# A change to a kernel

A Trainium2 kernel in raw Bass. Each change is traced through the code before it is run; then its result is given, and at the end why.

## The inputs

From the reference program:

~~~python
kernel_name = 'mk_seq_postln_d2_jaxref_r8_f1b02a'
~~~

The reference program's inputs, by name, type and shape:

~~~text
L0_attn_x: float32 [4, 1024, 128]
L0_attn_mask: int32 [4, 256]
L0_attn_Wq: float32 [128, 128]
L0_attn_bq: float32 [128]
L0_attn_Wk: float32 [128, 128]
L0_attn_bk: float32 [128]
L0_attn_Wv: float32 [128, 128]
L0_attn_bv: float32 [128]
L0_attn_Wo: float32 [128, 128]
L0_attn_bo: float32 [128]
L0_ffn_Wq: float32 [128, 2560]
L0_ffn_Wkv: float32 [128, 5120]
L0_ffn_Ws: float32 [128, 40]
L0_ffn_Wd: float32 [128, 40]
L0_ffn_Wo: float32 [64, 640]
L1_attn_Wq: float32 [128, 128]
L1_attn_bq: float32 [128]
L1_attn_Wk: float32 [128, 128]
L1_attn_bk: float32 [128]
L1_attn_Wv: float32 [128, 128]
L1_attn_bv: float32 [128]
L1_attn_Wo: float32 [128, 128]
L1_attn_bo: float32 [128]
L1_ffn_w_r: float32 [128, 1]
L1_ffn_b_r: float32 [1]
L1_ffn_W1: float32 [128, 512]
L1_ffn_b1: float32 [512]
L1_ffn_W2: float32 [512, 128]
L1_ffn_b2: float32 [128]
~~~

## The kernel

This version passes the check below. Parts that the changes do not touch are left out, as marked.

~~~python
import concourse.bass as bass
from concourse import mybir
from contextlib import ExitStack, nullcontext
F32 = mybir.dt.float32
F32R = mybir.dt.float32r
BF16 = mybir.dt.bfloat16
I32 = mybir.dt.int32
ALU = mybir.AluOpType
ACT = mybir.ActivationFunctionType
AX = mybir.AxisListType
P = 128
B, T, D = 4, 1024, 128
NT = T // P
# ... lines 14 to 35 left out
    for half in range(2):
# ... lines 37 to 54 left out
    for half in range(2):
# ... lines 56 to 111 left out
def linear_thirds(nc, x_dram, out, ps, ident, I, place, signals):
    ctx = ExitStack()
    with ctx:
# ... lines 115 to 136 left out
        share_rdy, vals_rdy, xb_rdy, moments, newton, normed, norm_steps = map(sem, ("share", "vals", "xb", "moments", "newton", "normed", "norm_steps"))
# ... lines 138 to 184 left out
        def _(pool):
# ... lines 186 to 205 left out
            def scaled_scan(b, j):
# ... lines 207 to 210 left out
                elif s >= 3:
# ... lines 212 to 221 left out
        def _(act):
            nc.scalar.preload_act_table(ACT.Exp)
            def piece(n, kind, b, half):
# ... lines 225 to 230 left out
                elif kind in ("q", "k"):
# ... lines 232 to 239 left out
                elif kind == "turn_share":
                    nc.scalar.copy(share_rows[:, cols], bank[0:H, :]).then_inc(used_act, 1)
                elif kind == "spread":
# ... lines 243 to 259 left out
        def _(pe):
            def piece(n, kind, b, half):
# ... lines 262 to 269 left out
                elif kind in ("q", "k"):
# ... lines 271 to 274 left out
                elif kind == "den":
# ... lines 276 to 278 left out
                elif kind == "turn_share":
                    pe.wait_ge(share_rdy, 2 * b + 2)
# ... lines 281 to 283 left out
                elif kind == "spread":
                    pe.wait_ge(*reads(index["turn_share", b, half]))
                    last = nc.tensor.matmul(bank, spread[:, :], share_rows[:, half * HALF:(half + 1) * HALF], start=True, stop=True)
                elif kind == "project":
# ... lines 288 to 328 left out
        def _(dve):
# ... lines 330 to 356 left out
            def shares(b):
# ... lines 358 to 363 left out
                nc.vector.reciprocal(share[:, :], den[:, :]).then_inc(share_rdy, 2)
# ... lines 365 to 428 left out
def switch_attention(nc, x, out, ps, ident, I, place, signals, past, with_max, flag, tag):
    NH, E, DH, TOP = 8, 5, 64, 3
    ED = E * DH
    U = 2 * NT
    HD2 = DH // 2
    HALF_W = 3 * HD2 * E
    NG = 2 * NH
    HALVES = ((0, HALF), (HALF, T))
    ctx = ExitStack()
    with ctx:
        sb = lambda name, shape, dt=F32: ctx.enter_context(nc.sbuf_tensor(tag + name, shape, dt))
        sem = signals.names(tag)
        w = sb("w", [P, 2, 2, 2, HALF_W], F32R)
        raw_w = sb("raw_w", [P, 2, HALF_W])
        wg = sb("wg", [P, NG * E])
        wo = sb("wo", [P, 3, D])
        ones = sb("ones", [P, P])
        xT = sb("xT", [P, T])
        xh, xl = sb("xh", [P, 2, T], F32R), sb("xl", [P, 2, T], F32R)
        gate = sb("gate", [P, NT, NG * E])
        g15 = sb("g15", [P, 2, NT, NH, 3, E])
        beats = sb("beats", [P, NT * NG, E, E], BF16)
        mask = sb("mask", [P, NT * NG, E])
        picked = sb("picked", [P, 2, NT, NH * E])
        gated = sb("gated", [P, 2, 2, HALF_W])
        tok = sb("tok", [P, 4, 3, NT, DH])
        kk = sb("kk", [P, 2, 2, HALF])
        qq = sb("qq", [P, 2, HALF])
        probs = sb("probs", [P, 4, T])
        psum = sb("psum", [P, 2, T])
        acc = sb("acc", [P, HALF])
        o = sb("o", [P, NT, DH])
        sums = o[:, 0:4, :].rearrange("p t d -> p (t d)")
        share, z = sb("share", [P, NT, E, DH]), sb("z", [P, 2, NT, E, DH])
        zT = sb("zT", [P, 3, HALF])
        yT = zT[:, 0, :]
        y = xT[:, :].rearrange("p (t c) -> p t c", t=NT)
        stats, mv, rs, tmp = sb("stats", [P, NT, 6]), sb("mv", [P, NT, 2]), sb("rs", [P, NT]), sb("tmp", [P, 2, NT])
        shift = sb("shift", [P, NT])
        recips, good, total = sb("recips", [P, B * NH * NT]), sb("good", [P, 1]), sb("total", [1, 1])
        ok = share[:, :, :, :].rearrange("p t e d -> p (t e d)")[:, 0:B * NH * NT]
        judged = sem("judged")
        if with_max:
            mx, neg_max = sb("mx", [P, NT]), sb("neg_max", [1, T])
            max_ps, max_rdy, neg_ps, neg_rdy = map(sem, ("max_ps", "max", "neg_ps", "neg"))
        w_in, wo_in, clear = sem("w_in"), sem("wo_in"), sem("clear")
        raw_in = sem("raw_in")
        w_high, w_low = sem("w_high"), sem("w_low")
        xT_ps, xT_sb, x_high, x_low, gate_ps, gate_exp = map(sem, ("xT_ps", "xT_sb", "x_high", "x_low", "gate_ps", "gate_exp"))
        proj_ps, mult, tok_rdy = map(sem, ("proj_ps", "mult", "tok_rdy"))
        turn_ps, sides_rdy = map(sem, ("turn_ps", "sides"))
        score_ps, exp_rdy, pv_done, psum_rdy = map(sem, ("score_ps", "exp", "pv", "psum_rdy"))
        sum_sb, sumT_ps = map(sem, ("sum_sb", "sumT_ps"))
        acc_sb, sum_ps, recip_rdy, accT_ps, o_rdy = map(sem, ("acc_sb", "sum_ps", "recip_rdy", "accT_ps", "o_rdy"))
        share_rdy, zT_ps, zT_sb, y_rdy, steps = map(sem, ("share_rdy", "zT_ps", "zT_sb", "y_rdy", "steps"))
        z_rdy = [sem("z_rdy0"), sem("z_rdy1")]
        norm_steps = sem("norm_steps")
        moments, newton, normed, z_last = map(sem, ("moments", "newton", "normed", "z_last"))
        proj_b = [ps[:, 0, :], ps[:, 1, :], ps[:, 6, :], ps[:, 7, :]]
        turn_b, acc_b = ps[:, 2, :], ps[:, 3, :]
        last_b = [ps[:, 2 + k, :] for k in range(6)] + [ps[:, k, :] for k in range(4)]
        sum_b = ps[:, 1, 0:2 * P]
        score_b = [ps[:, i:i + 2, :].rearrange("p a n -> p (a n)") for i in (4, 6)]
        MULT0, TOK0, EXP0, PV0, PSUM0, SUM0 = 2, 2, 2, 4, NT - 1, 2
# ... lines 493 to 498 stand in the diff
        Z_COPIES = 8
        WAYS = len(proj_b)
        def picked_of(b, h):
            return picked[:, b % 2, :, h * E:(h + 1) * E]
        def batches(eng, body):
            for b in range(B):
                body(b, b == 0, b == B - 1)
        def run_periods(eng, period):
            def batch(b, first, last):
                for h in range(NH):
                    period(b * NH + h, b, h, h % 2,
                           before=(b - 1, NH - 1) if h == 0 else (b, h - 1),
                           ahead=(h + 2) % NH,
                           start=first and h == 0,
                           has_next=not (last and h == NH - 1),
                           projecting=not (last and h >= NH - 2),
                           splitting=not (last and h + 3 >= NH),
                           slots=slots_of(b, h, first, last),
                           norm_last=not first,
                           gates_next=not last)
            batches(eng, batch)
        def last_z(half):
            return probs[:, 2 * half:2 * half + 2, :].rearrange("p a n -> p (a n)")[:, 0:3 * HALF].rearrange("p (k n) -> p k n", k=3)
        def last_y(half):
            return psum[:, half, 0:HALF]
        SLOTS = ("2A", "2B", "3A", "3B")
        def slots_of(b, h, first, last):
            if h == 0 and not last:
                return {slot: ("prepare", b + 1, k) for k, slot in enumerate(SLOTS)}
            if 1 <= h <= 3 and not first:
                return {slot: ("out", b - 1, k) for slot, k in zip(SLOTS, range(4 * (h - 1), min(4 * h, OUT_STEPS)))}
            return {}
        def copies_before(b, k):
            return Z_COPIES * b + k - k // 5
        block = ctx.enter_context(place)
        @block.sync
        def _(sp):
            sp.dma_start(wg[:, 0:NH * E], I["L0_ffn_Ws"]).then_inc(w_in, 16)
            sp.dma_start(wg[:, NH * E:], I["L0_ffn_Wd"]).then_inc(w_in, 16)
            def weights(n, h):
                if n:
                    sp.wait_ge(w_low, n)
                sp.dma_start(raw_w[:, :, :], I["L0_ffn_W"][h]).then_inc(raw_in, 16)
            for n in range(2):
                weights(n, n)
            for e in range(E):
                at = DH * (e % 2)
                sp.dma_start(wo[at:at + DH, e // 2, :], I["L0_ffn_Wo"][:, e * D:(e + 1) * D]).then_inc(wo_in, 16)
            weights(2, 2)
            def batch(b, first, last):
                for h in range(NH):
                    if not (last and h + 3 >= NH):
                        weights(b * NH + h + 3, (h + 3) % NH)
            batches(sp, batch)
        @block.gpsimd
        def _(pool):
            if past is not None:
                past.clear(pool)
            pool.sem_inc(psum_rdy, PSUM0)
            for half in range(2):
                pool.sem_inc(z_rdy[half], Z0)
            nc.gpsimd.memset(ones[:, :], 1.0).then_inc(clear, 1)
            nc.gpsimd.memset(beats[:, :, :, :], 0.0).then_inc(clear, 1)
            def low_weights(n, par):
                pool.wait_ge(w_high, n + 1)
                nc.gpsimd.tensor_tensor(w[:, par, 1, :, :], raw_w[:, :, :], w[:, par, 0, :, :].bitcast(F32), ALU.subtract).then_inc(w_low, 1)
            def add_probs(n, par, i):
                pool.wait_ge(exp_rdy, EXP0 + NT * n + i + 1)
                if i == 1:
                    pool.wait_ge(sum_ps, SUM0 + n - 1)
                    prev = probs[:, 0, :]
                else:
                    pool.wait_ge(psum_rdy, PSUM0 + (NT - 1) * n + i - 1)
                    prev = psum[:, par, :]
                nc.gpsimd.tensor_tensor(psum[:, par, :], prev, probs[:, i % 4, :], ALU.add).then_inc(psum_rdy, 1)
            def add_share(half, n, b, h):
                pool.wait_ge(share_rdy, SHARE0 + SHARES * n + SHARES // 2 * (half + 1))
                if h == 0:
                    pool.sem_inc(z_rdy[half], 1)
                    return
                pool.wait_ge(z_rdy[half], Z0 + n)
                some = slice(half * (NT // 2), (half + 1) * (NT // 2))
                zf, sf = (a.rearrange("p t e d -> p (t e d)") for a in (z[:, b % 2, some, :, :], share[:, some, :, :]))
                nc.gpsimd.tensor_tensor(zf, zf, sf, ALU.add).then_inc(z_rdy[half], 1)
            def period(n, b, h, par, before, ahead, start, has_next, projecting, splitting, slots, norm_last, gates_next):
                for i in range(1, NT):
# ... lines 585 to 595 stand in the diff
                st = Steps(pool, newton, NEWTON_STEPS * b)
                var, half_step = tmp[:, 0, :], tmp[:, 1, :]
                for _ in range(3):
                    st.link(nc.gpsimd.tensor_tensor(half_step, rs[:, :], rs[:, :], ALU.mult))
                    st.link(nc.gpsimd.tensor_tensor(half_step, half_step, var, ALU.mult))
                    st.link(nc.gpsimd.tensor_scalar(half_step, half_step, -0.5, 1.5, ALU.mult, ALU.add))
                    st.link(nc.gpsimd.tensor_tensor(rs[:, :], half_step, rs[:, :], ALU.mult))
                st.link(nc.gpsimd.tensor_tensor(shift[:, :], mv[:, :, 0], rs[:, :], ALU.mult))
                st.done(nc.gpsimd.tensor_scalar(shift[:, :], shift[:, :], -1.0, None, ALU.mult))
                assert st.n == NEWTON_STEPS, st.n
# ... lines 606 to 612 stand in the diff
            act.sem_inc(exp_rdy, EXP0)
            act.sem_inc(acc_sb, ACC0)
            act.sem_inc(share_rdy, SHARE0)
            def high_weights(n, par):
                act.wait_ge(raw_in, 16 * (n + 1))
                if not (isinstance(n, int) and n < 2):
                    act.wait_ge(proj_ps, U * (n - 1))
                nc.scalar.copy(w[:, par, 0, :, :], raw_w[:, :, :]).then_inc(w_high, 1)
            def turned_x(b, r):
                act.wait_ge(xT_ps, 2 * b + r + 1)
                if r == 0 and not (isinstance(b, int) and b == 0):
                    act.wait_ge(x_low, 2 * b)
                    act.wait_ge(normed, NT * max(b - 2, 0))
                lo, hi = HALVES[r]
                nc.scalar.copy(xT[:, lo:hi], turn_b).then_inc(xT_sb, 1)
            def gate_exps(b, r):
                act.wait_ge(gate_ps, 2 * b + r + 1)
                if not (isinstance(b, int) and b == 0):
                    act.wait_ge(steps, GATE_STEPS * b)
                nc.scalar.activation(gate[:, 4 * r:4 * r + 4, :], turn_b[:, 0:4 * NG * E].rearrange("p (t c) -> p t c", t=4), ACT.Exp, scale=-1.0).then_inc(gate_exp, 1)
            def split_x(b):
                act.wait_ge(xT_sb, 2 * b + 2)
                if b >= 2:
                    act.wait_ge(proj_ps, U * NH * (b - 1))
                for lo, hi in HALVES:
                    nc.scalar.copy(xh[:, b % 2, lo:hi], xT[:, lo:hi]).then_inc(x_high, 1)
            def copy_keys(n, par):
                act.wait_ge(turn_ps, 2 * n + 1)
                nc.scalar.copy(kk[:, par, 0, :], turn_b).then_inc(sides_rdy, 1)
                nc.scalar.copy(kk[0:DH, par, 1, :], turn_b[DH:P, :]).then_inc(sides_rdy, 1)
                nc.scalar.copy(kk[DH:P, par, 1, :], turn_b[0:DH, :]).then_inc(sides_rdy, 1)
            def copy_queries(n, par):
                act.wait_ge(turn_ps, 2 * n + 2)
                nc.scalar.copy(qq[:, par, :], turn_b).then_inc(sides_rdy, 1)
            def copy_acc(n):
                act.wait_ge(pv_done, PV0 + NT * (n + 1))
                act.wait_ge(accT_ps, ACCT0 + n)
                nc.scalar.copy(acc[:, :], acc_b).then_inc(acc_sb, 1)
            def gated_share(n, b, h, ts):
                if ts[0] == 0:
                    act.wait_ge(o_rdy, O0 + n + 1)
                    if h == 0:
                        act.wait_ge(zT_ps, ZT0 + OUT_STEPS * max(b - 1, 0))
                if ts[0] % 4 == 0:
                    act.wait_ge(z_rdy[ts[0] // 4], Z0 + n)
                for t in ts:
                    dst = z[:, b % 2, t, :, :] if h == 0 else share[:, t, :, :]
                    for e in range(E):
                        nc.scalar.activation(dst[:, e, :], o[:, t, :], ACT.Copy, scale=picked[:, b % 2, t, h * E + e:h * E + e + 1]).then_inc(share_rdy, 1)
# ... lines 662 to 667 stand in the diff
                for t in range(NT):
                    nc.scalar.activation(out[:, b * NT + t, :], y[:, t, :], ACT.Identity, bias=shift[:, t:t + 1], scale=rs[:, t:t + 1]).then_inc(normed, 1)
            def copy_out(b, k):
                if k % 5 == 4:
                    return
                act.wait_ge(zT_ps, ZT0 + OUT_STEPS * b + k + 1)
                if k % 5 == 3:
                    nc.scalar.copy(yT, turn_b).then_inc(zT_sb, 1)
                else:
                    n_rows = min(P, ED - k % 5 * P)
                    nc.scalar.copy(zT[0:n_rows, k % 5, :], turn_b[0:n_rows, :]).then_inc(zT_sb, 1)
            def probabilities(n, i):
                act.wait_ge(score_ps, NT * n + i + 1)
                act.wait_ge(pv_done, PV0 + NT * n + i - 3)
                act.wait_ge(psum_rdy, PSUM0 + (NT - 1) * n + (max(i - 4, 1) if i >= 4 else i - 3))
                nc.scalar.activation(probs[:, i % 4, :], score_b[i % 2], ACT.Exp).then_inc(exp_rdy, 1)
            def copy_slot(slots, name):
                if name in slots:
                    kind, b, k = slots[name]
                    if kind == "out":
                        copy_out(b, k)
                    elif k < 2:
                        turned_x(b, k)
                    else:
                        gate_exps(b, k - 2)
            def period(n, b, h, par, before, ahead, start, has_next, projecting, splitting, slots, norm_last, gates_next):
                for p in range(NT // 2):
                    if p == 0 and has_next:
                        copy_keys(n + 1, 1 - par)
                    if p >= 2:
# ... lines 698 to 704 stand in the diff
                        copy_sums(n - 1)
                    if p == 0 and has_next:
                        copy_queries(n + 1, 1 - par)
                    if p == 0 and h == 1 and gates_next:
                        split_x(b + 1)
                    if p == 1 and h == 7 and norm_last:
                        finish_norm(b - 1)
                    if p == 1 and splitting:
                        high_weights(n + 3, 1 - par)
                    if p >= 2:
                        copy_slot(slots, f"{p}B")
            for r in range(2):
                turned_x(0, r)
            for r in range(2):
                gate_exps(0, r)
            split_x(0)
            for n in range(2):
                high_weights(n, n)
            high_weights(2, 0)
            copy_keys(0, 0)
            copy_queries(0, 0)
            run_periods(act, period)
            last_n = B * NH - 1
            copy_acc(last_n)
            copy_sums(last_n)
            for k in range(6):
                act.wait_ge(zT_ps, ZT0 + OUT_STEPS * (B - 1) + k + 1)
                n_rows = min(P, ED - k % 3 * P)
                nc.scalar.copy(last_z(k // 3)[0:n_rows, k % 3, :], last_b[k][0:n_rows, :]).then_inc(zT_sb, 1)
            for half in range(2):
                act.wait_ge(zT_ps, ZT0 + OUT_STEPS * (B - 1) + 7 + half)
                nc.scalar.copy(last_y(half), last_b[6 + half]).then_inc(zT_sb, 1)
        @block.tensor
        def _(pe):
            pe.sem_inc(pv_done, PV0)
            pe.sem_inc(sum_ps, SUM0)
            pe.sem_inc(sumT_ps, SUMT0)
            pe.sem_inc(accT_ps, ACCT0)
            pe.sem_inc(zT_ps, ZT0)
            def prepare(b, k):
                r = k % 2
                if k == 2:
                    pe.wait_ge(xT_sb, 2 * b + 2)
                    pe.wait_ge(w_in, 16 * 2)
                for j in range(4):
                    t = 4 * r + j
                    if k < 2:
                        last = nc.tensor.transpose(turn_b[:, j * P:(j + 1) * P], x[:, b * NT + t, :], ident[:, :])
                    else:
                        last = nc.tensor.matmul(turn_b[:, j * NG * E:(j + 1) * NG * E], xT[:, t * P:(t + 1) * P], wg[:, :], start=True, stop=True)
                last.then_inc(xT_ps if k < 2 else gate_ps, 1)
            def prepared(b, k):
                pe.wait_ge(xT_sb if k < 2 else gate_exp, 2 * b + k % 2 + 1)
            def project(n, par, t, x_of, new_x):
                if t == 0:
                    pe.wait_ge(w_low, n + 1)
                if t % 4 == 0 and new_x:
                    pe.wait_ge(x_low, 2 * x_of + t // 4 + 1)
                for j in range(2):
                    u = 2 * t + j
                    pe.wait_ge(mult, MULT0 + max(U * n + u - WAYS + 1, 0))
# ... lines 766 to 784 left out
            def scores(n, par, i, has_next):
                if i == 0:
                    pe.wait_ge(sides_rdy, SIDES * (n + 1))
                if i % 2 or i == 0 and with_max:
                    pe.wait_ge(mult, MULT0 + min(U * (n + 2) + 4 * (i // 2 + 1), U * B * NH))
# ... lines 790 to 793 left out
                for side, (lo, hi) in enumerate(HALVES):
                    rows = slice(DH * side, DH * side + DH)
# ... lines 796 to 800 left out
            def query_max(n, par, has_next):
                pe.wait_ge(exp_rdy, EXP0 + NT * n)
                for qt in range(NT):
                    if qt >= 2:
                        pe.wait_ge(max_rdy, NT * n + qt - 1)
                    rows = slice(DH * (qt // 4), DH * (qt // 4) + DH)
# ... lines 807 to 819 left out
            def products(n, par, i):
# ... lines 821 to 823 left out
                for half, (lo, hi) in enumerate(HALVES):
                    last = nc.tensor.matmul(acc_b[DH * half:DH * half + DH, :], tok[:, n % 4, 2, i, :], probs[:, i % 4, lo:hi], start=(i == 0), stop=(i == NT - 1))
                last.then_inc(pv_done, 1)
            def sum_probs(n, par):
                pe.wait_ge(psum_rdy, PSUM0 + (NT - 1) * (n + 1))
                pe.wait_ge(mult, MULT0 + min(U * (n + 3) + 4, U * B * NH))
# ... lines 830 to 843 left out
            def project_out_step(b, k):
                half, kind = k // 5, k % 5
                if k == 0:
                    for part in range(2):
                        pe.wait_ge(z_rdy[part], Z0 + NH * (b + 1))
                if kind < 3:
                    n_rows = min(P, ED - kind * P)
# ... lines 851 to 853 left out
                elif kind == 3:
                    pe.wait_ge(wo_in, 16 * E)
                    for c in range(3):
                        n_rows = min(P, ED - c * P)
# ... lines 858 to 866 left out
            def slot(slots, name, n):
                if name in slots:
# ... lines 869 to 872 left out
                    elif kind == "prepare":
                        prepared(b, k - 1)
                    if kind == "out":
                        out_left(b, k)
                    if kind == "prepare":
                        prepare(b, k)
                    else:
                        project_out_step(b, k)
            def slots_left(n, b, h):
                if h == 1 and b < B - 1:
                    prepared(b + 1, 3)
                if 2 <= h <= 4 and b > 0:
                    out_left(b - 1, min(4 * (h - 1), OUT_STEPS))
            def period(n, b, h, par, before, ahead, start, has_next, projecting, splitting, slots, norm_last, gates_next):
                for p in range(NT // 2):
                    steps = (2 * p, 2 * p + 1)
                    if projecting:
                        for t in steps:
                            project(n + 2, par, t, b + 1 if h >= NH - 2 else b, h == NH - 2)
                    if p == 0 and has_next:
                        slots_left(n, b, h)
                        turn_keys(n + 1)
                    if p == 1 and not start:
                        if has_next:
                            pe.wait_ge(sides_rdy, SIDES * (n + 2))
                        turn_sums(n - 1)
                    if p >= 2:
                        slot(slots, f"{p}A", n)
                    for i in steps:
                        scores(n, par, i, has_next)
                    if p or not start:
                        for i in steps:
                            products(*((n, par, i - 2) if p else (n - 1, 1 - par, NT - 2 + i)))
                    if p == 0 and not start:
                        sum_probs(n - 1, 1 - par)
                    if p == 0 and has_next:
                        turn_queries(n + 1)
                    if p == 1 and not start:
                        turn_acc(n - 1)
                    if p >= 2:
                        slot(slots, f"{p}B", n)
            for k in range(4):
                prepare(0, k)
                prepared(0, k)
            for n in range(2):
                for t in range(NT):
                    project(n, n, t, 0, True)
            pe.wait_ge(clear, 2)
            turn_keys(0)
            turn_queries(0)
            run_periods(pe, period)
            last_n = B * NH - 1
            for i in (NT - 2, NT - 1):
                products(last_n, last_n % 2, i)
            sum_probs(last_n, last_n % 2)
            turn_sums(last_n)
            turn_acc(last_n)
            pe.wait_ge(o_rdy, O0 + B * NH)
            pe.wait_ge(mult, MULT0 + U * B * NH)
            pe.wait_ge(exp_rdy, EXP0 + NT * B * NH)
            pe.wait_ge(wo_in, 16 * E)
            for k in range(6):
# ... lines 935 to 941 stand in the diff
                last.then_inc(zT_ps, 1)
            for half in range(2):
                pe.wait_ge(zT_sb, Z_COPIES * (B - 1) + 3 * half + 3)
                if half == 0 and not with_max:
                    turn_counts(nc, pe, judged, good, ident, last_b[2][0:1, 0:P])
                for c in range(3):
                    n_rows = min(P, ED - c * P)
                    last = nc.tensor.matmul(last_b[6 + half], wo[0:n_rows, c, :], last_z(half)[0:n_rows, c, :], start=(c == 0), stop=(c == 2))
                last.then_inc(zT_ps, 1)
            for half in range(2):
                pe.wait_ge(zT_sb, Z_COPIES * (B - 1) + 7 + half)
                for j in range(4):
                    last = nc.tensor.transpose(last_b[8 + half][:, j * P:(j + 1) * P], last_y(half)[:, j * P:(j + 1) * P], ident[:, :])
                last.then_inc(zT_ps, 1)
        @block.vector
        def _(dve):
            dve.sem_inc(mult, MULT0)
            dve.sem_inc(tok_rdy, TOK0)
            dve.sem_inc(o_rdy, O0)
            def split_x(b):
                for r, (lo, hi) in enumerate(HALVES):
                    dve.wait_ge(x_high, 2 * b + r + 1)
                    nc.vector.tensor_tensor(xl[:, b % 2, lo:hi], xT[:, lo:hi], xh[:, b % 2, lo:hi].bitcast(F32), ALU.subtract).then_inc(x_low, 1)
            def gate_parts(b):
                st = Steps(dve, steps, GATE_STEPS * b)
                dve.wait_ge(gate_exp, 2 * b + 2)
                gb = gate[:, :, :]
                st.done(nc.vector.tensor_scalar(gb, gb, 1.0, None, ALU.add))
                yield
                st.settle_apart()
                for t in range(0, NT, 2):
                    st.done(nc.vector.reciprocal(gb[:, t:t + 2, :], gb[:, t:t + 2, :]))
                    yield
                st.settle()
                g = gb.rearrange("p t (g e) -> p (t g) e", e=E)
                for e in range(E):
                    for lo, hi, op in ((0, e, ALU.is_ge), (e + 1, E, ALU.is_gt)):
                        if lo < hi:
                            st.done(nc.vector.tensor_tensor(beats[:, :, e, lo:hi], g[:, :, lo:hi], g[:, :, e:e + 1].broadcast_to([P, NT * NG, hi - lo]), op))
                            yield
                st.settle()
                for c in range(0, NT * NG, NT * NG // 4):
                    some = slice(c, c + NT * NG // 4)
                    st.done(nc.vector.reduce_sum(mask[:, some, :], beats[:, some, :, :], AX.X))
                    yield
                st.settle()
                st.done(nc.vector.tensor_scalar(mask[:, :, :], mask[:, :, :], float(TOP), None, ALU.is_lt))
                yield
                st.settle()
                m = mask[:, :, :].rearrange("p (t s g) e -> p t s (g e)", t=NT, s=2)
                if b >= 2:
                    dve.wait_ge(share_rdy, SHARE0 + SHARES * NH * (b - 1))
                st.done(nc.vector.tensor_copy(picked[:, b % 2, :, :], m[:, :, 1, :]))
                yield
                by_head = lambda a: a.rearrange("p t (h e) -> p t h e", e=E)
                gs, gd = by_head(gb[:, :, 0:NH * E]), by_head(gb[:, :, NH * E:])
                laid = g15[:, b % 2, :, :, :, :]
                for j in (1, 2):
                    st.done(nc.vector.tensor_tensor(laid[:, :, :, j, :], gs, by_head(m[:, :, 0, :]), ALU.mult))
                    yield
                st.done(nc.vector.scalar_tensor_tensor(laid[:, :, :, 0, :], gd, float(DH) ** -0.5, by_head(m[:, :, 1, :]), ALU.mult, ALU.mult))
                st.settle()
                assert st.n == GATE_STEPS, st.n
            def gate_part(n, b, h, t, j):
                if j == 0:
                    dve.wait_ge(tok_rdy, TOK0 + NT * n + t - 1)
                u = 2 * t + j
                dve.wait_ge(proj_ps, U * n + u + 1)
                g = g15[:, b % 2, t, h, :, :]
                shape = lambda a: a.rearrange("p (j d e) -> p j d e", j=3, e=E)
                nc.vector.tensor_tensor(shape(gated[:, t % 2, j, :]), shape(proj_b[u % WAYS][:, 0:HALF_W]),
                                        g.unsqueeze(2).broadcast_to([P, 3, HD2, E]), ALU.mult).then_inc(mult, 1)
            def sum_experts(n, t):
                dve.wait_ge(mult, MULT0 + U * n + 2 * t + 2)
                if t == 0:
                    dve.wait_ge(pv_done, PV0 + NT * max(n - 3, 0))
                nc.vector.tensor_reduce(tok[:, n % 4, :, t, :].rearrange("p j (f d) -> p f j d", f=2), gated[:, t % 2, :, :].rearrange("p f (j d e) -> p f j d e", j=3, e=E), AX.X, ALU.add).then_inc(tok_rdy, 1)
            def reciprocals(n):
                dve.wait_ge(sumT_ps, SUMT0 + n + 1)
                nc.vector.reciprocal(recips[:, bass.ds(n * NT, NT)].rearrange("p (j m) -> p j m", j=4), turn_b[:, 0:2 * P].rearrange("p (m j c) -> p j m c", m=2, j=4)[:, :, :, 0]).then_inc(recip_rdy, 1)
            def add_residual(b, half):
                dve.wait_ge(zT_ps, ZT0 + OUT_STEPS * b + 5 * half + 5)
                if half == 0:
                    dve.wait_ge(normed, NT * b)
                some = slice(4 * half, 4 * half + 4)
                nc.vector.tensor_tensor(y[:, some, :], turn_b.rearrange("p (t c) -> p t c", t=4), x[:, b * NT + 4 * half:b * NT + 4 * half + 4, :], ALU.add).then_inc(y_rdy, 1)
            def finish_slot(slots, name):
                if name in slots:
                    kind, b, k = slots[name]
                    if kind == "out" and k % 5 == 4:
                        add_residual(b, k // 5)
# ... lines 1033 to 1039 stand in the diff
                dve.wait_ge(y_rdy, 2 * b + 2)
                if b:
                    dve.wait_ge(newton, NEWTON_STEPS * b)
                    dve.wait_ge(normed, NT * b)
                st = Steps(dve, moments, MOMENT_STEPS * b)
                for half in range(2):
                    for t in range(4 * half, 4 * half + 4):
                        st.done(nc.vector.bn_stats(stats[:, t, :], y[:, t, :]))
                    yield
                st.settle()
                for t in range(NT):
                    st.done(nc.vector.bn_aggr(mv[:, t, :], stats[:, t, :]))
                yield
                st.settle()
                st.link(nc.vector.tensor_scalar(tmp[:, 0, :], mv[:, :, 1], LN_EPS, None, ALU.add))
# ... lines 1055 to 1066 stand in the diff
                dve.wait_ge(normed, NT * b)
                dve.wait_ge(newton, NEWTON_STEPS * b)
                for half in range(2):
                    dve.wait_ge(zT_ps, ZT0 + OUT_STEPS * b + 9 + half)
                    some = slice(4 * half, 4 * half + 4)
                    nc.vector.tensor_tensor(y[:, some, :], last_b[8 + half].rearrange("p (t c) -> p t c", t=4), x[:, b * NT + 4 * half:b * NT + 4 * half + 4, :], ALU.add).then_inc(y_rdy, 1)
                dve.wait_ge(y_rdy, 2 * b + 2)
                st = Steps(dve, norm_steps)
                layer_norm(nc, st, y, out[:, b * NT:(b + 1) * NT, :], stats, mv, rs, tmp)
                st.settle()
            def max_rows(n):
                for qt in range(NT):
                    dve.wait_ge(max_ps, NT * n + qt + 1)
                    nc.vector.reduce_max(mx[:, qt:qt + 1], score_b[qt % 2], AX.X).then_inc(max_rdy, 1)
                for half, (lo, hi) in enumerate(HALVES):
                    dve.wait_ge(neg_ps, 2 * n + half + 1)
                    nc.vector.tensor_scalar(neg_max[:, lo:hi], turn_b[0:1, :], -1.0, None, ALU.mult).then_inc(neg_rdy, 1)
            def period(n, b, h, par, before, ahead, start, has_next, projecting, splitting, slots, norm_last, gates_next):
                if gates_next and h == 1:
                    waiting["gates"] = gate_parts(b + 1)
                if norm_last and h == 4:
                    waiting["norm"] = moment_parts(b - 1)
                for p in range(NT // 2):
                    steps = (2 * p, 2 * p + 1)
                    if p == 2 and not start:
                        normalize(n - 1)
                    if projecting:
                        for t in steps:
                            for j in range(2):
                                gate_part(n + 2, b + 1 if h >= NH - 2 else b, ahead, t, j)
                    if p == 0 and with_max:
                        max_rows(n)
                    if p == 1 and not start:
                        reciprocals(n - 1)
                    if p >= 2:
                        finish_slot(slots, f"{p}A")
                        finish_slot(slots, f"{p - 1}B")
                    if projecting:
                        for t in steps:
                            sum_experts(n + 2, t)
                    if gates_next and h == 1 and p == 2:
                        split_x(b + 1)
                    if gates_next and (2 <= h <= 5 or h == 1 and p == 3):
# ... lines 1110 to 1115 stand in the diff
                    for _ in waiting["gates"]:
                        pass
            waiting = {}
            dve.wait_ge(clear, 2)
            split_x(0)
            for _ in gate_parts(0):
                pass
            for n in range(2):
                for t in range(NT):
                    for j in range(2):
                        gate_part(n, 0, n, t, j)
                    sum_experts(n, t)
            run_periods(dve, period)
# ... lines 1129 to 1135 stand in the diff
            last_norm(B - 1)
def rotary_attention(nc, x, out, ps, ident, I, place, signals, tag):
    G = 4
    NG = H // G
    STEPS = G // 2 * NT
    BS = NG * STEPS
    NP = H // 2
    Z_PIECES = [(kind, half) for half in range(2) for kind in ("turn_out", "project_out")]
    X_PIECES = ([("turn_x", 0), ("turn_x", 1)] + [(kind, half) for kinds in (("q", "q_sw"), ("k", "k_sw")) for half in range(2) for kind in kinds]
                + [("v", 0), ("v", 1)])
    NZ, NX = len(Z_PIECES), len(X_PIECES)
    TURN = 4
    Z_AT, NORM_AT, X_AT = 5, 9, 14
    with_max = True
    ctx = ExitStack()
    with ctx:
        sb = lambda name, shape, dt=F32: ctx.enter_context(nc.sbuf_tensor(tag + name, shape, dt))
        sem = signals.names(tag)
        wq, wk, wv, wo, wq_sw, wk_sw = (sb(n, [P, D]) for n in ("wq", "wk", "wv", "wo", "wq_sw", "wk_sw"))
        rows = sb("rows", [1, 6, D])
        b_col = sb("b_col", [P, 4])
        b_all = sb("b_all", [P, 2, D])
        cos, sin = sb("cos", [P, T]), sb("sin", [P, T])
        ones = sb("ones", [1, P])
        xs, xT, xb = sb("xs", [P, NT, D]), sb("xT", [P, T]), sb("xb", [P, NT, D])
        rot, part = sb("rot", [P, HALF]), sb("part", [P, HALF])
        split = sb("split", [P, 4, T], F32R)
        keys = sb("keys", [P, 2, T], F32R)
        qpad = sb("qpad", [P, 2, G, T], F32R)
        v = sb("v", [P, B * NT, D])
        vg = sb("vg", [P, 2, NT, G, 32])
        probs = sb("probs", [P, 2, 2, T])
        acc = sb("acc", [P, 2, HALF])
        ao, aoT = sb("ao", [P, NT, D]), sb("aoT", [P, T])
        y = sb("y", [P, NT, D])
        stats, mv, rs, tmp = sb("stats", [P, NT, 6]), sb("mv", [P, NT, 2]), sb("rs", [P, NT]), sb("tmp", [P, 2, NT])
        recips, ok, good, total = sb("recips", [P, B * H * NT]), sb("ok", [P, B * H * NT]), sb("good", [P, 1]), sb("total", [1, 1])
        judged = sem("judged")
        if with_max:
            mx, neg_max = sb("mx", [P, 2, NT]), sb("neg_max", [1, 2, T])
            max_ps, max_rdy, neg_ps, neg_rdy = map(sem, ("max_ps", "max", "neg_ps", "neg"))
        w_in, swapped, clear, bias_ps, bias_sb = map(sem, ("w_in", "swapped", "clear", "bias_ps", "bias_sb"))
        x_in, filled, used, rope_steps = map(sem, ("x_in", "filled", "used", "rope_steps"))
        xb_rdy, vg_rdy, laid_out, laid_first = map(sem, ("xb_rdy", "vg_rdy", "laid_out", "laid_first"))
        staged = [sem("staged0"), sem("staged1")]
        score_ps, exp_rdy, pv_done, acc_sb, accT_ps, recip_rdy, ao_rdy, norm_steps = map(sem, ("score_ps", "exp", "pv", "acc_sb", "accT_ps", "recip_rdy", "ao_rdy", "norm_steps"))
        score_b = [ps[:, i:i + 2, :].rearrange("p a n -> p (a n)") for i in (0, 2)]
        acc_b = [ps[:, 4, :], ps[:, 5, :]]
        accT_b, piece_b = ps[:, 6, :], ps[:, 7, :]
        W_IN = 16 * 10
        SC, VC = 2 * STEPS, STEPS
        NORM_STEPS = LN_STEPS + 1
        ROPE_STEPS = 2 * 2 * 5
        DMAS = 1 + G
        heads_dram = nc.dram_tensor(tag + "heads", [B, 2, H, 4, HD, T], F32).ap()
        def z_index(b, k):
            return NX + (NZ + NX) * b + k
        def x_index(xb_no, k):
            return k if isinstance(xb_no, int) and xb_no == 0 else z_index(xb_no - 1, NZ + k)
        def bank_of(index):
            early = isinstance(index, int) and index < NX
# ... lines 1197 to 1288 left out
        def _(pe):
# ... lines 1290 to 1300 left out
            def piece(index, kind, half, b):
# ... lines 1302 to 1316 left out
                for j in range(4):
# ... lines 1318 to 1320 left out
                    elif kind == "turn_out":
                        last = nc.tensor.transpose(cols, ao[:, t, :], ident[:, :])
                    elif kind == "v":
                        last = nc.tensor.matmul(cols, xT[:, t * P:(t + 1) * P], wv[:, :], start=True, stop=True)
                    elif kind == "project_out":
# ... lines 1326 to 1386 left out
            def batch(b, first, last):
                at = pieces(b, first, last)
                for i in range(BS):
# ... lines 1390 to 1392 left out
                    elif not first:
# ... lines 1394 to 1404 left out
        def _(dve):
# ... lines 1406 to 1414 left out
            def piece(index, kind, half, b):
# ... lines 1416 to 1421 left out
                elif kind == "turn_out":
                    nc.vector.tensor_copy(aoT[:, cols], bank).then_inc(used, 1)
                elif kind == "v":
                    nc.vector.tensor_tensor(v[:, bass.ds(b * NT + 4 * half, 4), :], tiles, b_all[:, 0, :].unsqueeze(1).broadcast_to([P, 4, D]), ALU.add).then_inc(used, 1)
                elif kind == "project_out":
# ... lines 1427 to 1429 left out
                elif kind in ("q", "k"):
# ... lines 1431 to 1495 left out
def rotary_twos(nc, x, out, ps, ident, I, place, signals, past, ahead, flag, tag):
# ... lines 1497 to 1510 left out
    with ctx:
# ... lines 1512 to 1647 left out
        def _(pe):
            pe.sem_inc(score_ps, ONE + SC)
            pe.sem_inc(pv_done, ONE + STEPS)
            def piece(index, kind, half, b, turned=0):
# ... lines 1652 to 1668 left out
                for j in range(4):
# ... lines 1670 to 1672 left out
                    elif kind == "turn_out":
                        last = nc.tensor.transpose(cols, ao[:, t, :], ident[:, :])
                    elif kind == "v":
                        last = nc.tensor.matmul(cols, xT[:, t * P:(t + 1) * P], wv[:, :], start=True, stop=True)
                    elif kind == "project_out":
# ... lines 1678 to 1739 left out
        def _(dve):
# ... lines 1741 to 1743 left out
            def piece(index, kind, half, b):
# ... lines 1745 to 1752 left out
                elif kind == "turn_out":
                    nc.vector.tensor_copy(aoT[:, cols], bank).then_inc(used, 1)
                elif kind == "v":
                    nc.vector.tensor_tensor(v[:, bass.ds(b * NT + 4 * half, 4), :], tiles, b_all[:, 0, :].unsqueeze(1).broadcast_to([P, 4, D]), ALU.add).then_inc(used, 1)
                elif kind == "project_out":
# ... lines 1758 to 1760 left out
                elif kind in ("q", "k"):
# ... lines 1762 to 2232 left out
~~~

## The check

Each version is built for the chip and then run in the instruction-level simulator with its race detector on. The run must end, and the outputs must be finite and agree with the reference within bounds. A version can fail by a data race, a semaphore race, a deadlock, NaN or inf, wrong values, a read of memory that it has not written, or a refusal by the build. The simulator fills memory that was never written with NaN and refuses most reads of bytes that still belong to an earlier tile.

## Change 1, to the kernel above

~~~diff
--- before.py
+++ after.py
@@ -493,6 +493,7 @@
         ACC0 = ACCT0 = SUMT0 = O0 = SHARE0 = Z0 = ZT0 = 1
         SHARES = NT * E
         SIDES = 4
+        ALONE = B * NH - 3
         MOMENT_STEPS, NEWTON_STEPS = 2 * NT + 2, 14
         GATE_STEPS = 2 + 4 + 2 * (E - 1) + 4 + 1 + 4
         OUT_STEPS = 10
@@ -585,11 +586,11 @@
                     add_probs(n, par, i)
                     if i == 3 and norm_last and h == 6:
                         inverse_roots(b - 1)
-                    if i == 1 and n >= 2:
+                    if i == 1 and 2 <= n < ALONE + 2:
                         add_share(1, n - 2, *((b, h - 2) if h >= 2 else (b - 1, NH - 2 + h)))
                     if i == 5 and splitting:
                         low_weights(n + 3, 1 - par)
-                    if i == 7 and not start:
+                    if i == 7 and not start and n - 1 < ALONE:
                         add_share(0, n - 1, *before)
             def inverse_roots(b):
                 pool.wait_ge(moments, MOMENT_STEPS * (b + 1))
@@ -606,7 +607,6 @@
             for n in range(3):
                 low_weights(n, n % 2)
             run_periods(pool, period)
-            add_share(1, B * NH - 2, B - 1, NH - 2)
         @block.scalar
         def _(act):
             nc.scalar.preload_act_table(ACT.Exp)
@@ -662,6 +662,8 @@
             def copy_sums(n):
                 act.wait_ge(sum_ps, SUM0 + n + 1)
                 act.wait_ge(sumT_ps, SUMT0 + n)
+                if n > ALONE:
+                    act.wait_ge(z_last, SHARES * (n - ALONE))
                 nc.scalar.copy(sums, sum_b).then_inc(sum_sb, 1)
             def finish_norm(b):
                 act.wait_ge(newton, NEWTON_STEPS * (b + 1))
@@ -698,7 +700,7 @@
                         copy_slot(slots, f"{p}A")
                     for i in (2 * p, 2 * p + 1):
                         probabilities(n, i)
-                        if p >= 2 and not start:
+                        if p >= 2 and not start and n - 1 < ALONE:
                             gated_share(n - 1, *before, (2 * i - 8, 2 * i - 7))
                     if p == 0 and not start:
                         copy_acc(n - 1)
@@ -935,7 +937,7 @@
                 half, c = k // 3, k % 3
                 n_rows = min(P, ED - c * P)
                 if c == 0:
-                    pe.wait_ge(z_last, ED // DH * 4 * (half + 1))
+                    pe.wait_ge(z_last, 2 * SHARES + SHARES // 2 * (half + 1))
                 for j in range(4):
                     flat = z[:, (B - 1) % 2, 4 * half + j, :, :].rearrange("p e d -> p (e d)")
                     last = nc.tensor.transpose(last_b[k][0:n_rows, j * P:(j + 1) * P], flat[:, c * P:c * P + n_rows], ident[:, :])
@@ -1033,7 +1035,9 @@
             def normalize(n):
                 dve.wait_ge(accT_ps, ACCT0 + n + 1)
                 dve.wait_ge(recip_rdy, n + 1)
-                dve.wait_ge(share_rdy, SHARE0 + SHARES * n)
+                dve.wait_ge(share_rdy, SHARE0 + SHARES * min(n, ALONE))
+                if n > ALONE:
+                    dve.wait_ge(z_last, SHARES * (n - ALONE))
                 nc.vector.tensor_tensor(o[:, :, :].rearrange("p (j f) d -> p f j d", f=2), turn_b.rearrange("p (j f d) -> p f j d", j=4, f=2),
                                         recips[:, bass.ds(n * NT, NT)].rearrange("p (f j) -> p f j", f=2).unsqueeze(3).broadcast_to([P, 2, 4, DH]), ALU.mult).then_inc(o_rdy, 1)
             def moment_parts(b):
@@ -1055,12 +1059,15 @@
                 st.done(nc.vector.tensor_scalar(rs[:, :].bitcast(I32), tmp[:, 0, :].bitcast(I32), -0.5, float(0x5F3759DF), ALU.mult, ALU.add))
                 assert st.n == MOMENT_STEPS, st.n
                 yield
-            def last_shares(n):
-                for half in range(2):
-                    dve.wait_ge(z_rdy[half], Z0 + n)
+            def last_shares(n, ts):
+                if n > ALONE:
+                    dve.wait_ge(z_last, SHARES * (n - ALONE))
+                elif ts[0] == 0:
+                    for half in range(2):
+                        dve.wait_ge(z_rdy[half], Z0 + n)
                 dve.wait_ge(o_rdy, O0 + n + 1)
                 b, h = n // NH, n % NH
-                for t in range(NT):
+                for t in ts:
                     for e in range(E):
                         nc.vector.scalar_tensor_tensor(z[:, b % 2, t, e, :], o[:, t, :], picked[:, b % 2, t, h * E + e:h * E + e + 1], z[:, b % 2, t, e, :], ALU.mult, ALU.add).then_inc(z_last, 1)
             def last_norm(b):
@@ -1110,6 +1117,8 @@
                         next(waiting["gates"], None)
                         if h < 5:
                             next(waiting["gates"], None)
+                    if p >= 2 and n - 1 >= ALONE:
+                        last_shares(n - 1, range(4 * p - 8, 4 * p - 4))
                     if norm_last and h in (4, 5) and p % 2:
                         next(waiting["norm"])
                 if gates_next and h == 5:
@@ -1129,7 +1138,7 @@
             last_n = B * NH - 1
             reciprocals(last_n)
             normalize(last_n)
-            last_shares(last_n)
+            last_shares(last_n, range(NT))
             if not with_max:
                 count_safe(nc, dve, judged, recips[:, :], ok, good)
                 raise_flag(nc, dve, judged, last_b[2][0:1, 0:P], total, P * B * NH * NT, flag[0:1, 0:1])
~~~

### Trace

1. The hunks, in order.
 - `ALONE = B * NH - 3`: a constant, 32 - 3 = 29.
 - Pool: both `add_share` calls in `period` are bounded, and the trailing `add_share(1, B * NH - 2, ...)` is removed. These touch `z`, `share`, `z_rdy`, `share_rdy`.
 - `copy_sums`: a wait on `z_last` before the write of `sums` (which is `o[:, 0:4, :]`).
 - ACT `gated_share` is bounded by `n - 1 < ALONE`.
 - PE final transposes: the `z_last` threshold changes.
 - `normalize`: the `share_rdy` target is capped and a `z_last` wait is added.
 - `last_shares(n, ts)`: waits rewritten, loop over `ts`.
 - DVE `period` calls `last_shares(n - 1, ...)` at p = 2 and 3.
 - The tail call takes `range(NT)`.

2. Which heads go where? ACT in period n handles head n-1 < 29, hence heads 0..28. Pool half 0 runs when n-1 < 29: heads 0..28. Pool half 1 runs for 2 <= n < 31: heads 0..28, the last in period 30. DVE runs when n-1 >= 29: period 30 gives head 29, period 31 gives head 30, and the tail gives head 31. Every head is covered once. At p = 2 the range is `range(0, 4)`, at p = 3 it is `range(4, 8)`, so all 8 tiles are covered.

3. Semaphore totals. SHARES = 8 * 5 = 40. `share_rdy` starts at 1 and ends at 1 + 40 * 29 = 1161. Pool's largest wait is for head 28, half 1: 1 + 1120 + 40 = 1161, reached. `normalize(29)`, `(30)` and `(31)` wait for 1 + 40 * 29 = 1161, reached. `gate_parts(3)` needs 1 + 640. `z_rdy` starts at 1 and each half gains 29, ending at 30. `last_shares(29)` waits for 1 + 29 = 30, reached. `project_out_step` for b = 2 needs 1 + 24 = 25; the printed final batch uses `z_last`, not `z_rdy`.

4. `z_last` gets 40 per head from DVE only: 40, 80, 120. PE waits 80 + 20 = 100 for half 0 and 120 for half 1. `last_shares(31)` runs t ascending with 5 increments each, so t = 0..3 is complete at 100. This matches the slice `4 * half + j` that PE transposes. The old value, 5 * 4 * (half + 1), was the same quantity for a single head. Only one engine increments, and its queue is strict FIFO by the Trainium skill's PSUM page, so no other source can meet the waits.

5. Can DVE read `z` for head 29 before Pool has finished head 28? `z[:, 1, ...]` is batch 3's buffer. `last_shares(29, range(0, 4))` meets `elif ts[0] == 0` and waits for both halves at 30. The call with `range(4, 8)` skips that wait, but it follows on the same queue, and the p = 2 call covered both halves. Head 30 then adds to the elements head 29 wrote: `dve.wait_ge(z_last, 40)` requires all of them. Head 31 waits for 80. The Trainium skill's VectorE page says that the DRAIN after each op does not make a read after a write on that engine safe, and names a semaphore among what does; these waits supply it.

6. `o` has several users. `normalize(29)` overwrites head 28's `o`; its reader is ACT `gated_share(28)`, and 1161 covers it. `normalize(30)` waits `z_last` 40, all reads of head 29; `normalize(31)` waits 80. Reading after writing: `last_shares` waits `o_rdy, O0 + n + 1`, so head 29 needs 31, the count after `normalize(29)`.

7. Does `copy_sums` trample `o` while DVE reads it? For n = 29 the preceding readers are ACT's own `gated_share(28)`, issued in period 29; its reads of tiles 0 to 3 come before ACT's last exponentials of head 29, which Pool's `add_probs` waits for, PE's `sum_probs` waits for Pool's `psum_rdy`, and `copy_sums(29)` waits for `sum_ps`. For n = 30 the wait is `z_last >= 40`, which implies that `normalize(29)` wrote and head 29's shares finished reading. For n = 31 the wait is 80. The write by `copy_sums(30)` and the later write by `normalize(30)` are ordered through `sum_sb`, the sums' transposition, `sumT_ps`, `recip_rdy`. The body of `turn_sums` is left out, but the diff leaves it alone.

8. Could the new ACT wait close a cycle? In period 31 ACT calls `copy_sums(30)` and needs DVE's period 30, p = 2 and 3. That needs `normalize(29)`: `accT_ps` from PE's `turn_acc(29)` in period 30 p = 1, after ACT's `copy_acc(29)` in period 30 p = 0, and `recip_rdy` after `copy_sums(29)`, which carries no `z_last` wait. It also needs Pool's `add_share(1, 28)` at period 30 i = 1, whose `add_probs` needs the first two exponentials of head 30 and `sum_ps` for head 29's predecessor; all come no later than period 30. Nothing there needs ACT's period 31. The tail `copy_sums(31)` needs 80, from DVE's period 31, which depends on `copy_sums(30)` and `copy_acc(30)`, both earlier on ACT. No cycle.

9. Does the removed Pool call or the moved `z_rdy` wait leave something uncovered? `ok` aliases `share`, and `count_safe` writes it on DVE after `last_shares(31)`. The final users of `share` are ACT and Pool for head 28. DVE waited `z_rdy` at 30 for both halves in period 30, so Pool's reads are finished. The last-stage banks and `probs` are guarded by PE's `o_rdy`, `mult`, `exp_rdy` and `sum_probs` waits, none altered.

10. `picked[:, 1]` for batch 3 is written by `gate_parts(3)` in batch 2, finished by h = 5 with `st.settle()`. No batch 4 overwrites it. The DVE instruction is the one already used for head 31: `o` and `z` start at partition 0, so neither the quadrant hazard nor a PSUM operand arises. Arithmetic per head is still `z + o * picked`.

11. `moment_parts` advances only at h = 4 and 5 (n = 28, 29), and gates are absent in the last batch, so the new DVE calls at n = 30 and 31 cut into no `Steps` sequence.

12. Forecast: no fault emerges. The riskiest new access is ACT's write of `sums` over `o` while DVE may still read it for heads 29 and 30; `act.wait_ge(z_last, SHARES * (n - ALONE))` closes it. The expected result is a pass, with left-out bodies the remaining doubt.

Verdict before the run: it passes the check (chance of passing: 90 in 100).

### Result

The version passed the check. It also gave the right result on a Trainium2 chip.

## Why change 1 passed

A near version failed with a data race:

~~~text
RaceCondition: Single-core race (core 0)
WRITE(b_o) without proper synchronization with prior op READ(b_o) which is DVE instruction #1207, but this WRITE is only synchronized with DVE instructions through #1201.
Prior Instruction I-12952 : DVE TensorScalarPtr out=[dt.float32@b_z_set+2816:[[5120, 128], [1, 64]]] in=[dt.float32@b_o_set:[[512, 128], [1, 64]], dt.float32@b_picked_set+349:[[640, 128], [1, 1]], dt.float32@b_z_set+2816:[[5120, 128], [1, 64]]] op0=AluOpType.mult reverse0=False op1=AluOpType.add reverse1=False apply_transpose=False is_tensor_scalar_addr=False is_scalar_tensor_tensor=True is_tensor_tensor_scan=False negate_second_output=False  update:S[b_z_last]++1
[cut]
~~~

From that version to this one:

~~~diff
--- before.py
+++ after.py
@@ -663,4 +663,6 @@
                 act.wait_ge(sum_ps, SUM0 + n + 1)
                 act.wait_ge(sumT_ps, SUMT0 + n)
+                if n > ALONE:
+                    act.wait_ge(z_last, SHARES * (n - ALONE))
                 nc.scalar.copy(sums, sum_b).then_inc(sum_sb, 1)
             def finish_norm(b):
~~~

The easiest place to break is `sums`, which is `o[:, 0:4, :]`. Before the change, ACT itself read `o` in `gated_share` and then overwrote it in `copy_sums`, both on one strict FIFO queue (the Trainium skill). Only head 31 was read by DVE, and no `copy_sums` followed it.

The change moves heads 29 and 30 to DVE's `last_shares`, so the `sum_ps` wait in `copy_sums`, which follows ACT's later exponentials and so covered ACT's reads, does not cover those reads. `act.wait_ge(z_last, SHARES * (n - ALONE))` replaces it: `copy_sums(30)` waits for 40, all reads of head 29, and `copy_sums(31)` for 80.

The near version lacks exactly those two lines. Its message reports an unsynchronized WRITE to `b_o` after DVE #1207, with DVE synchronized only through #1201. The operands give the read: `z` offset 2816 is 2560 + 256, batch parity 1, t = 0, e = 4; `picked` offset 349 is 320 + 29, so h = 5. That is head 29. The writer is cut from the message, but the two lines that remove the fault act only in `copy_sums` for heads 30 and 31, and `copy_sums(30)` is the first such write after head 29's shares.

The deciding rule comes from the code and the message: a write by another engine must be ordered after the last read, here by a wait for the count of that read. `normalize` carries the same wait for its own overwrite.

The trace in hindsight. Step 7 decided the case, and step 12 named the very line whose absence makes the near version race. The recount holds: ALONE 29, `share_rdy` 1161, `z_rdy` 30, `z_last` 40, 80, 100 and 120. The pass settles, for the simulator, step 8's question of a cycle, and the chip run also gave the right result. Step 7 named the body of `turn_sums` as left out, and step 9 rested partly on the final-stage waits of `sum_probs`, whose body is only partly printed.

To carry over. When the reads of a shared buffer move to another engine, check each later write by the old engine that aliases it, since the waits that covered the old reads may not cover the new ones, and the write must be ordered after them, here by a wait counting the new reads.
